# DLRM top tower: embedding lookups, pairwise dot products, three-layer MLP

A Trainium2 kernel in raw Bass, and a series of changes to it. Each change is traced through the code, then its result is given.

The batch of 512 rows is worked in four chunks of 128. Nine small tables are looked up as one-hot matmuls on the Tensor engine, with each table split into a `high` and a `low` part; the other 18 tables are gathered by indirect DMA and transposed through the two `tp` banks, in five groups per chunk. Per chunk the Tensor engine then forms dot products in `gram`, the Vector and Scalar engines copy them to `pairs` and `stage`, the Sync queue moves `stage` into `pairs` by DMA, and the matmuls of layers 1 and 2 follow one chunk behind, those of layer 3 two chunks behind. Layer 1 uses `acc[0]`, `acc[1]`, `gram[0]` and `gram[1]` for its four blocks, even blocks being read by the Vector engine and odd ones by the Scalar engine. Semaphore counts, computed by helpers such as `h1_done`, `h1_left` and `moved_count`, are what orders the engines.

## The inputs

The reference program's inputs, by name, type and shape:

~~~text
dense_ctx: float32 [512, 16]
ids: int32 [512, 27]
tbl_0: float32 [1250, 128]
tbl_1: float32 [12500, 128]
tbl_2: float32 [125000, 128]
tbl_3: float32 [1000, 128]
tbl_4: float32 [1000, 128]
tbl_5: float32 [1250, 128]
tbl_6: float32 [1250, 128]
tbl_7: float32 [1000, 128]
tbl_8: float32 [1000, 128]
tbl_9: float32 [1250, 128]
tbl_10: float32 [1250, 128]
tbl_11: float32 [12500, 128]
tbl_12: float32 [1000, 128]
tbl_13: float32 [1000, 128]
tbl_14: float32 [12500, 128]
tbl_15: float32 [12500, 128]
tbl_16: float32 [1000, 128]
tbl_17: float32 [1250, 128]
tbl_18: float32 [1250, 128]
tbl_19: float32 [1000, 128]
tbl_20: float32 [1000, 128]
tbl_21: float32 [1250, 128]
tbl_22: float32 [12500, 128]
tbl_23: float32 [1250, 128]
tbl_24: float32 [12500, 128]
tbl_25: float32 [1250, 128]
tbl_26: float32 [1000, 128]
W_top1: float32 [367, 512]
b_top1: float32 [512]
W_top2: float32 [512, 256]
b_top2: float32 [256]
W_top3: float32 [256, 1]
~~~

## The kernel

This version passes the check below.

~~~python
from contextlib import ExitStack
import concourse.bass as bass
from concourse import mybir
F32 = mybir.dt.float32
F32R = mybir.dt.float32r
I32 = mybir.dt.int32
U32 = mybir.dt.uint32
ALU = mybir.AluOpType
ACT = mybir.ActivationFunctionType
P = 128
QUAD = 32
QUADS = P // QUAD
BANK = 512
TGROUP = 4
PICK_ROWS = 8
ROWBUFS = 3
WARMUP = 12
TILES = 4
PICKED = (3, 4, 7, 8, 12, 13, 16, 19, 20)
def low_columns(features):
    return features - 1 - QUADS * TILES
def pair_place(lower, upper, features):
    low = low_columns(features)
    if upper > low:
        return (upper - low - 1) % QUADS, lower, (upper - low - 1) // QUADS
    return (upper - 1) // (TILES - 1), moved_row(features) + lower, (upper - 1) % (TILES - 1)
def moved_row(features):
    return features - 1 - QUADS
def slot_order(features):
    return list(PICKED) + [t for t in range(features) if t not in PICKED]
def dlrm_tower(nc, ids, ids_picked, dense, picked, gathered, w1, b1, w2, b2, w3, out):
    K = len(picked)
    F = K + len(gathered)
    CHUNKS = ids.shape[1]
    DROWS, B = dense.shape[1:]
    D = gathered[0].shape[1]
    H1 = w1.shape[2]
    H2 = w2.shape[2]
    OB1, OB2 = H1 // P, H2 // P
    PR = picked[0].shape[0] // PICK_ROWS
    BLOCKS = P // QUADS
    REGION = 2 * (BANK // P)
    REGIONS = BLOCKS // REGION
    assert D == P and B == CHUNKS * P == BANK and F <= QUAD - DROWS and OB1 == 4 and OB2 == 2
    LOW = low_columns(F)
    MOVED = moved_row(F)
    PER_QUADRANT = TILES - 1
    MOVES = -(-LOW // PER_QUADRANT)
    assert 0 < LOW <= QUADS * PER_QUADRANT and MOVED + LOW <= QUAD and CHUNKS == ROWBUFS + 1
    assert w1.shape[1] == TILES
    GROUPS = [(a, min(a + TGROUP, F)) for a in range(K, F, TGROUP)]
    NG = len(GROUPS)
    LASTK = PICK_ROWS - 1
    HALFK = PICK_ROWS // 2
    assert K >= TILES and K >= NG and NG % 2 == 1
    with ExitStack() as ctx:
        def sb(name, shape, dt=F32):
            return ctx.enter_context(nc.sbuf_tensor(name, shape, dt))
        def ps(name, shape):
            return ctx.enter_context(nc.psum_tensor(name, shape, F32))
        def sem(name):
            return ctx.enter_context(nc.semaphore(name))
        idx = sb("idx", [P, CHUNKS, F - K], I32)
        rows = sb("rows", [P, ROWBUFS, F - K, D])
        embT = sb("embT", [P, CHUNKS, BLOCKS, QUADS, QUAD])
        pairs = sb("pairs", [P, TILES, B])
        stage = sb("stage", [LOW, 2, LOW, P])
        ident = sb("ident", [P, P])
        w1_sb = sb("w1_sb", [P, TILES, H1])
        w2_sb = sb("w2_sb", [P, OB1, H2])
        w3_sb = sb("w3_sb", [P, OB2])
        b1_sb = sb("b1_sb", [P, OB1])
        b2_sb = sb("b2_sb", [P, OB2])
        zero = sb("zero", [P, 1])
        h1 = sb("h1", [P, 2, OB1, P])
        h2 = sb("h2", [P, 2, OB2, P])
        y_sb = sb("y_sb", [1, B])
        rownum = sb("rownum", [PR, PICK_ROWS])
        wanted = sb("wanted", [PR, 2, B], I32)
        table = sb("table", [PR, 2, PICK_ROWS, D])
        high = sb("high", [PR, 2, PICK_ROWS, D], F32R)
        low = sb("low", [PR, 2, PICK_ROWS, D], F32R)
        onehot = sb("onehot", [PR, 2, PICK_ROWS, B], F32R)
        last_negated = sb("last_negated", [PR, 1])
        one = sb("one", [PR, 1])
        off = sb("off", [PR, B])
        tp = [ps(f"tp{i}", [P, TGROUP, P]) for i in range(2)]
        gram = [ps(f"gram{i}", [P, REGION, P]) for i in range(2)]
        acc = [ps(f"acc{i}", [P, BANK]) for i in range(2)]
        s_ids = sem("s_ids")
        s_w1 = sem("s_w1")
        s_small = sem("s_small")
        s_dense = sem("s_dense")
        s_y = sem("s_y")
        s_rownum = sem("s_rownum")
        s_table = [sem(f"s_table{i}") for i in range(2)]
        s_wanted = [sem(f"s_wanted{i}") for i in range(2)]
        s_gath = [[sem(f"s_gath{c}_{q}") for q in range(NG)] for c in range(CHUNKS)]
        s_zeroident = sem("s_zeroident")
        s_zero = sem("s_zero")
        s_ident = sem("s_ident")
        s_padded = sem("s_padded")
        s_cleared = sem("s_cleared")
        s_onehot = sem("s_onehot")
        s_lasthot = sem("s_lasthot")
        s_consts = sem("s_consts")
        s_negated = sem("s_negated")
        s_off = sem("s_off")
        s_high = sem("s_high")
        s_low = sem("s_low")
        s_pick = sem("s_pick")
        s_pickout = sem("s_pickout")
        s_tp = sem("s_tp")
        s_emb = [sem(f"s_emb{i}") for i in range(2)]
        s_gram = sem("s_gram")
        s_pairs = [sem(f"s_pairs_{e}") for e in ("dve", "act")]
        s_moved = [sem(f"s_moved{i}") for i in range(2)]
        s_h1 = sem("s_h1")
        s_h1out = [sem(f"s_h1out{i}") for i in range(2)]
        s_h2 = sem("s_h2")
        s_h2out = [sem(f"s_h2out{i}") for i in range(2)]
        s_yacc = sem("s_yacc")
        s_yout = sem("s_yout")
        def h1_bank(o):
            return acc[o][:, 0:P] if o < 2 else gram[o - 2][:, 0, :]
        def emb_out(copy, n):
            a, b = GROUPS[n % NG]
            return copy(embT[:, n // NG, :, :, a:b].rearrange("d g s t -> d s g t"),
                        tp[n % 2][:, 0:b - a, :].rearrange("d t (s g) -> d s g t", s=QUADS))
        def pairs_out(copy, c, h, quadrants):
            for s in quadrants:
                b0 = s * BLOCKS + h * REGION
                rows_of = gram[h % 2][QUAD * s:QUAD * s + F]
                for j in range(QUADS):
                    at = s * (F - 1) + LOW + j
                    copy(pairs[QUAD * j:QUAD * j + F, :, c * P + b0:c * P + b0 + REGION],
                         rows_of[:, :, at:at + QUADS * (TILES - 1) + 1:QUADS].rearrange("p g r -> p r g"))
                last = copy(stage[:, c % 2, :, b0:b0 + REGION],
                            rows_of[0:LOW, :, s * (F - 1):s * (F - 1) + LOW].rearrange("p g r -> p r g"))
            return last
        H1_LAST = (2, 3, 0, 1)
        def h1_order(c):
            return H1_LAST if c == CHUNKS - 1 else tuple(range(OB1))
        def moved_count(c):
            return 16 * MOVES * (c // 2 + 1)
        def h1_done(c, o):
            return c * OB1 + h1_order(c).index(o) + 1
        def h1_left(c, o):
            return 2 * c + h1_order(c).index(o) // 2 + 1
        def h2_bank(c, o):
            return h1_bank(h1_order(c)[o])
        def y_bank(c):
            return acc[0][0:1, 0:P] if c < CHUNKS - 2 else tp[c % 2][0:1, 0, :]
        def groups_after(c, o):
            if c == 0:
                return range(NG + 2, 2 * NG)
            if c + 1 == CHUNKS:
                return []
            after = [range(0, 2), range(2, 3), range(3, 4), range(4, NG)][o]
            return [NG * (c + 1) + q for q in after]
        block = ctx.enter_context(nc.Block())
        @block.sync
        def _(sp):
            def load_picked(i):
                if i >= 2:
                    sp.wait_ge(s_onehot, (i - 1) * LASTK)
                    sp.wait_ge(s_lasthot, i - 1)
                sp.dma_start(wanted[:, i % 2, :],
                             ids_picked[i:i + 1, :].to_broadcast([PR, B])).then_inc(s_wanted[i % 2], 16)
                if i >= 2:
                    sp.wait_ge(s_low, i - 1)
                rows_of = picked[i].rearrange("(p k) d -> p k d", k=PICK_ROWS)
                cut = PR // 16 * 16
                for a, b in ((0, cut), (cut, PR)):
                    sp.dma_start(table[a:b, i % 2, :, :], rows_of[a:b]).then_inc(s_table[i % 2], 16)
            sp.dma_start(idx[:, :, :], ids).then_inc(s_ids, 16)
            load_picked(0)
            load_picked(1)
            sp.dma_start(w2_sb[:, :, :], w2).then_inc(s_small, 16)
            sp.dma_start(w3_sb[:, :], w3).then_inc(s_small, 16)
            sp.dma_start(b1_sb[:, :], b1).then_inc(s_small, 16)
            sp.dma_start(b2_sb[:, :], b2).then_inc(s_small, 16)
            for i in range(2, K):
                load_picked(i)
            sp.dma_start(w1_sb[:, :, :], w1).then_inc(s_w1, 16)
            sp.wait_ge(s_cleared, TILES)
            for j in range(QUADS):
                top = QUAD * (j + 1)
                sp.dma_start(pairs[top - DROWS:top, TILES - 1, :], dense[j]).then_inc(s_dense, 16)
            def store_y(c):
                sp.wait_ge(s_yout, c + 1)
                sp.dma_start(out[c], y_sb[0:1, c * P:(c + 1) * P]).then_inc(s_y, 16)
            for c in range(CHUNKS):
                for e in range(2):
                    sp.wait_ge(s_pairs[e], REGIONS * (c + 1))
                for j in range(MOVES):
                    u0, u1 = PER_QUADRANT * j, min(PER_QUADRANT * (j + 1), LOW)
                    sp.dma_start(pairs[QUAD * j + MOVED:QUAD * j + MOVED + u1, 0:u1 - u0, c * P:(c + 1) * P],
                                 stage[0:u1, c % 2, u0:u1, :]).then_inc(s_moved[c % 2], 16)
                if c > 0:
                    store_y(c - 1)
            store_y(CHUNKS - 1)
            sp.wait_ge(s_y, 16 * CHUNKS)
        @block.gpsimd
        def _(pool):
            nc.gpsimd.iota(rownum[:, :], base=0, pattern=[[1, PICK_ROWS]], channel_multiplier=PICK_ROWS,
                           allow_small_or_imprecise_dtypes=True).then_inc(s_rownum, 1)
            nc.gpsimd.iota(last_negated[:, :], base=-LASTK, pattern=[[0, 1]], channel_multiplier=-PICK_ROWS,
                           allow_small_or_imprecise_dtypes=True).then_inc(s_negated, 1)
            nc.gpsimd.memset(ident[:, :], 0.0).then_inc(s_zeroident, 1)
            pool.wait_ge(s_zeroident, 1)
            nc.gpsimd.affine_select(out=ident[:, :], in_=ident[:, :], compare_op=ALU.not_equal, fill=1.0,
                                    base=0, pattern=[[-1, P]], channel_multiplier=1).then_inc(s_ident, 1)
            pool.wait_ge(s_ids, 16)
            for c in range(CHUNKS):
                if c == ROWBUFS:
                    pool.wait_ge(s_tp, NG)
                for q, (a, b) in enumerate(GROUPS):
                    for t in range(a - K, b - K):
                        pool.indirect_dma_start(
                            rows[:, c % ROWBUFS, t, :], None, gathered[t],
                            bass.IndirectOffsetOnAxis(ap=idx[:, c, t:t + 1].bitcast(U32), axis=0),
                        ).then_inc(s_gath[c][q], 16)
        @block.tensor
        def _(pe):
            def pick(i):
                pe.wait_ge(s_high, i + 1)
                if i >= 2:
                    pe.wait_ge(s_pickout, i - 1)
                for k in range(HALFK):
                    pe.wait_ge(s_onehot, i * LASTK + k + 1)
                    nc.tensor.matmul(acc[i % 2][:, :], high[:, i % 2, k, :], onehot[:, i % 2, k, :],
                                     start=(k == 0), stop=False)
                pe.wait_ge(s_low, i + 1)
                for k in range(HALFK):
                    nc.tensor.matmul(acc[i % 2][:, :], low[:, i % 2, k, :], onehot[:, i % 2, k, :],
                                     start=False, stop=False)
                for k in (LASTK, *range(HALFK, LASTK)):
                    if k == LASTK:
                        pe.wait_ge(s_lasthot, i + 1)
                    else:
                        pe.wait_ge(s_onehot, i * LASTK + k + 1)
                    for part in (high, low):
                        last = nc.tensor.matmul(acc[i % 2][:, :], part[:, i % 2, k, :], onehot[:, i % 2, k, :],
                                                start=False, stop=(k == LASTK - 1 and part is low))
                last.then_inc(s_pick, 1)
            def transposes(n):
                c, q = n // NG, n % NG
                a, b = GROUPS[q]
                pe.wait_ge(s_gath[c][q], 16 * (b - a))
                if n >= 2:
                    pe.wait_ge(s_emb[n % 2], n // 2)
                for t in range(a, b):
                    last = nc.tensor.transpose(tp[n % 2][:, t - a, :], rows[:, c % ROWBUFS, t - K, :], ident[:, :])
                last.then_inc(s_tp, 1)
            def gram_region(c, h):
                n = c * REGIONS + h
                if h < 2 and c >= 2:
                    pe.wait_ge(s_h1out[h], h1_left(c - 2, 2 + h))
                if n >= 2:
                    for e in range(2):
                        pe.wait_ge(s_pairs[e], n - 1)
                for i in range(REGION):
                    four = embT[:, c, h * REGION + i, :, :]
                    last = nc.tensor.matmul(
                        gram[h % 2][:, i, 0:QUADS * (F - 1)].rearrange("p (s n) -> p s n", s=QUADS),
                        four.rearrange("d s n -> d (s n)"), four[:, :, 1:F], start=True, stop=True)
                last.then_inc(s_gram, 1)
            def layer1(c, o, tiles=range(TILES)):
                if tiles[0] == 0 and c < CHUNKS - 1 or tiles[0] == TILES - 1:
                    first = tiles[0]
                else:
                    first = None
                for r in tiles:
                    last = nc.tensor.matmul(h1_bank(o), w1_sb[:, r, o * P:(o + 1) * P],
                                            pairs[:, r, c * P:(c + 1) * P], start=(r == first),
                                            stop=(r == tiles[-1] and tiles[0] == 0))
                if tiles[0] == 0:
                    last.then_inc(s_h1, 1)
            def layer2(c):
                order = h1_order(c)
                for i in order:
                    pe.wait_ge(s_h1out[i % 2], h1_left(c, i))
                    for o in range(OB2):
                        if i == order[0] and o == 1:
                            pe.wait_ge(s_h1out[1], h1_left(c, order[1]))
                        last = nc.tensor.matmul(h2_bank(c, o), w2_sb[:, i, o * P:(o + 1) * P],
                                                h1[:, c % 2, i, :], start=(i == order[0]), stop=(i == order[-1]))
                        if i == order[-1]:
                            last.then_inc(s_h2, 1)
            def layer3(c):
                for i in range(OB2):
                    pe.wait_ge(s_h2out[i], c + 1)
                    last = nc.tensor.matmul(y_bank(c), w3_sb[:, i:i + 1], h2[:, c % 2, i, :],
                                            start=(i == 0), stop=(i == OB2 - 1))
                last.then_inc(s_yacc, 1)
            pe.wait_ge(s_ident, 1)
            for _ in range(WARMUP):
                nc.tensor.matmul(acc[1][:, 0:P], ident[:, :], ident[:, :], start=True, stop=True)
            for i in range(K):
                pick(i)
                if i < NG:
                    transposes(i)
            transposes(NG)
            transposes(NG + 1)
            pe.wait_ge(s_padded, 1)
            pe.wait_ge(s_pickout, K)
            for c in range(CHUNKS):
                for bank in range(2):
                    pe.wait_ge(s_emb[bank], (NG * (c + 1) + 1 - bank) // 2)
                for h in range(REGIONS):
                    gram_region(c, h)
                    if h == 0 and c >= 2:
                        layer3(c - 2)
                if c == 0:
                    for n in groups_after(c, None):
                        transposes(n)
                    continue
                if c == 1:
                    pe.wait_ge(s_w1, 16)
                    pe.wait_ge(s_small, 64)
                    pe.wait_ge(s_dense, 16 * QUADS)
                pe.wait_ge(s_moved[(c - 1) % 2], moved_count(c - 1))
                for o in range(OB1):
                    if o == 0 and c >= 2:
                        pe.wait_ge(s_yout, c - 1)
                    if o >= 2:
                        for e in range(2):
                            pe.wait_ge(s_pairs[e], REGIONS * c + o + 1)
                    layer1(c - 1, o)
                    for n in groups_after(c, o):
                        transposes(n)
                layer2(c - 1)
            c = CHUNKS - 1
            for o in H1_LAST:
                if o < 2:
                    pe.wait_ge(s_h2out[o], c)
                layer1(c, o, [TILES - 1])
            layer3(c - 1)
            pe.wait_ge(s_moved[c % 2], moved_count(c))
            for o in H1_LAST:
                layer1(c, o, range(TILES - 1))
            layer2(c)
            layer3(c)
        @block.vector
        def _(dve):
            def transposed(n):
                if n == NG or (n % 2 == 0 and n > NG):
                    dve.wait_ge(s_tp, n + 1)
                    emb_out(nc.vector.tensor_copy, n).then_inc(s_emb[n % 2], 1)
            def h1_block(c, o):
                dve.wait_ge(s_h1, h1_done(c, o))
                nc.vector.tensor_scalar(h1[:, c % 2, o, :], h1_bank(o), b1_sb[:, o:o + 1], 0.0,
                                        ALU.add, ALU.max).then_inc(s_h1out[0], 1)
            def h2_block(c):
                dve.wait_ge(s_h2, c * OB2 + 1)
                nc.vector.tensor_scalar(h2[:, c % 2, 0, :], h2_bank(c, 0), b2_sb[:, 0:1], 0.0,
                                        ALU.add, ALU.max).then_inc(s_h2out[0], 1)
            def y_row(c):
                dve.wait_ge(s_yacc, c + 1)
                nc.vector.tensor_copy(y_sb[0:1, c * P:(c + 1) * P], y_bank(c)).then_inc(s_yout, 1)
            nc.vector.memset(zero[:, :], 0.0).then_inc(s_zero, 1)
            nc.vector.memset(one[:, :], 1.0).then_inc(s_consts, 1)
            dve.wait_ge(s_rownum, 1)
            for i in range(K):
                dve.wait_ge(s_wanted[i % 2], 16 * (i // 2 + 1))
                if i >= 2:
                    dve.wait_ge(s_pick, i - 1)
                for k in range(LASTK):
                    if k == HALFK:
                        dve.wait_ge(s_high, i + 1)
                        nc.vector.tensor_tensor(low[:, i % 2], table[:, i % 2], high[:, i % 2].bitcast(F32),
                                                ALU.subtract).then_inc(s_low, 1)
                    nc.vector.tensor_scalar(onehot[:, i % 2, k, :], wanted[:, i % 2, :], rownum[:, k:k + 1],
                                            None, ALU.is_equal).then_inc(s_onehot, 1)
            transposed(NG)
            transposed(NG + 1)
            dve.wait_ge(s_cleared, TILES)
            dve.wait_ge(s_small, 64)
            for c in range(CHUNKS):
                if c >= 2:
                    h2_block(c - 2)
                    dve.wait_ge(s_moved[c % 2], moved_count(c - 2))
                for h in range(REGIONS):
                    dve.wait_ge(s_gram, c * REGIONS + h + 1)
                    pairs_out(nc.vector.tensor_copy, c, h, (0, 1)).then_inc(s_pairs[0], 1)
                    if h == 0 and c >= 2:
                        y_row(c - 2)
                for o in range(OB1) if c > 0 else [None]:
                    if c > 0 and o % 2 == 0:
                        h1_block(c - 1, o)
                    for n in groups_after(c, o):
                        transposed(n)
            c = CHUNKS - 1
            h2_block(c - 1)
            y_row(c - 1)
            h1_block(c, 2)
            h1_block(c, 0)
            h2_block(c)
            y_row(c)
        @block.scalar
        def _(act):
            def transposed(n):
                if n < NG or (n % 2 == 1 and n > NG):
                    act.wait_ge(s_tp, n + 1)
                    emb_out(nc.scalar.copy, n).then_inc(s_emb[n % 2], 1)
            def h1_block(c, o):
                act.wait_ge(s_h1, h1_done(c, o))
                nc.scalar.activation(h1[:, c % 2, o, :], h1_bank(o), ACT.Relu,
                                     bias=b1_sb[:, o:o + 1]).then_inc(s_h1out[1], 1)
            def h2_block(c):
                act.wait_ge(s_h2, c * OB2 + 2)
                nc.scalar.activation(h2[:, c % 2, 1, :], h2_bank(c, 1), ACT.Relu,
                                     bias=b2_sb[:, 1:2]).then_inc(s_h2out[1], 1)
            def split(i):
                act.wait_ge(s_table[i % 2], 32 * (i // 2 + 1))
                if i >= 2:
                    act.wait_ge(s_pick, i - 1)
                nc.scalar.copy(high[:, i % 2], table[:, i % 2]).then_inc(s_high, 1)
            def last_onehot(i):
                act.wait_ge(s_wanted[i % 2], 16 * (i // 2 + 1))
                if i >= 1:
                    act.wait_ge(s_lasthot, i)
                if i >= 2:
                    act.wait_ge(s_pick, i - 1)
                nc.scalar.activation(off[:, :], wanted[:, i % 2, :], ACT.Abs,
                                     bias=last_negated[:, :]).then_inc(s_off, 1)
                act.wait_ge(s_off, i + 1)
                nc.scalar.activation(onehot[:, i % 2, LASTK, :], off[:, :], ACT.Relu,
                                     bias=one[:, :], scale=-1.0).then_inc(s_lasthot, 1)
            act.wait_ge(s_zero, 1)
            pads = embT[:, :, :, :, F:QUAD].rearrange("d c g s n -> d (c g s) n")
            nc.scalar.copy(pads, zero[:, :].unsqueeze(2).to_broadcast(list(pads.shape))).then_inc(s_padded, 1)
            act.wait_ge(s_negated, 1)
            act.wait_ge(s_consts, 1)
            split(0)
            last_onehot(0)
            split(1)
            last_onehot(1)
            for i in range(K):
                if i < TILES:
                    nc.scalar.copy(pairs[:, i, :], zero[:, :].to_broadcast([P, B])).then_inc(s_cleared, 1)
                act.wait_ge(s_pick, i + 1)
                if i + 2 < K:
                    split(i + 2)
                nc.scalar.copy(embT[:, :, :, :, i].rearrange("d c g s -> d c s g"),
                               acc[i % 2][:, :].rearrange("d (c s g) -> d c s g", c=CHUNKS, s=QUADS),
                               ).then_inc(s_pickout, 1)
                if i + 2 < K:
                    last_onehot(i + 2)
                if i < NG:
                    transposed(i)
            act.wait_ge(s_cleared, TILES)
            act.wait_ge(s_small, 64)
            for c in range(CHUNKS):
                if c >= 2:
                    h2_block(c - 2)
                    act.wait_ge(s_moved[c % 2], moved_count(c - 2))
                for h in range(REGIONS):
                    act.wait_ge(s_gram, c * REGIONS + h + 1)
                    pairs_out(nc.scalar.copy, c, h, (2, 3)).then_inc(s_pairs[1], 1)
                for o in range(OB1) if c > 0 else [None]:
                    if c > 0 and o % 2 == 1:
                        h1_block(c - 1, o)
                    for n in groups_after(c, o):
                        transposed(n)
            c = CHUNKS - 1
            h2_block(c - 1)
            h1_block(c, 3)
            h1_block(c, 1)
            h2_block(c)
def kernel(**inputs):
    import numpy as np
    import concourse.bacc as bacc
    from concourse.bass_utils import run_bass_kernel_spmd
    ids, dense, w1 = inputs["ids"], inputs["dense_ctx"], inputs["W_top1"]
    B, F = ids.shape
    h1 = w1.shape[1]
    drows = dense.shape[1] // QUADS
    order = slot_order(F)
    slot_of = {t: n for n, t in enumerate(order)}
    placed = np.zeros((QUADS, QUAD, TILES, h1), w1.dtype)
    pair = 0
    for t in range(F):
        for u in range(t + 1, F):
            lower, upper = sorted((slot_of[t], slot_of[u]))
            placed[pair_place(lower, upper, F)] = w1[pair]
            pair += 1
    placed[:, QUAD - drows:, TILES - 1] = w1[pair:].reshape(QUADS, drows, h1)
    K = len(PICKED)
    laid = {
        "ids": ids[:, order[K:]].reshape(B // P, P, F - K).transpose(1, 0, 2),
        "ids_picked": ids[:, order[:K]].T,
        "dense": dense.T.reshape(QUADS, drows, B),
        "w1": placed.reshape(P, TILES, h1),
        "b1": inputs["b_top1"].reshape(-1, P).T,
        "w2": inputs["W_top2"].reshape(h1 // P, P, -1).transpose(1, 0, 2),
        "b2": inputs["b_top2"].reshape(-1, P).T,
        "w3": inputs["W_top3"].reshape(-1, P).T,
    }
    for t in range(F):
        laid[f"tbl_{t}"] = inputs[f"tbl_{t}"]
    nc = bacc.Bacc("TRN2", target_bir_lowering=False, num_devices=1)
    arrays, ap = {}, {}
    for name, a in laid.items():
        a = np.ascontiguousarray(a)
        arrays[f"in_{name}_dram"] = a
        ap[name] = nc.dram_tensor(f"in_{name}_dram", a.shape, mybir.dt.from_np(a.dtype), kind="ExternalInput").ap()
    out = nc.dram_tensor("out_y_dram", (B // P, 1, P), F32, kind="ExternalOutput").ap()
    tables = [ap[f"tbl_{t}"] for t in order]
    dlrm_tower(nc, ap["ids"], ap["ids_picked"], ap["dense"], tables[:K], tables[K:],
               ap["w1"], ap["b1"], ap["w2"], ap["b2"], ap["w3"], out)
    r = run_bass_kernel_spmd(nc, [arrays], core_ids=[0])
    return r.results[0]["out_y_dram"].reshape(B, 1)
~~~

## The check

Each version is built for the chip and then run in the instruction-level simulator with its race detector on. The run must end, and the outputs must be finite and agree with the reference within bounds. A version can fail by a data race (a PSUM bank conflict among them), a semaphore race, a deadlock, NaN or inf, wrong values, a read of memory that it has not written, or a refusal by the build. The simulator fills memory that was never written with NaN and refuses most reads of bytes that still belong to an earlier tile.

## Change 1, to the kernel above

~~~diff
--- before.py
+++ after.py
@@ -147,8 +147,6 @@
             return c * OB1 + h1_order(c).index(o) + 1
         def h1_left(c, o):
             return 2 * c + h1_order(c).index(o) // 2 + 1
-        def h2_bank(c, o):
-            return h1_bank(h1_order(c)[o])
         def y_bank(c):
             return acc[0][0:1, 0:P] if c < CHUNKS - 2 else tp[c % 2][0:1, 0, :]
         def groups_after(c, o):
@@ -277,17 +275,14 @@
                                             stop=(r == tiles[-1] and tiles[0] == 0))
                 if tiles[0] == 0:
                     last.then_inc(s_h1, 1)
-            def layer2(c):
-                order = h1_order(c)
-                for i in order:
-                    pe.wait_ge(s_h1out[i % 2], h1_left(c, i))
-                    for o in range(OB2):
-                        if i == order[0] and o == 1:
-                            pe.wait_ge(s_h1out[1], h1_left(c, order[1]))
-                        last = nc.tensor.matmul(h2_bank(c, o), w2_sb[:, i, o * P:(o + 1) * P],
-                                                h1[:, c % 2, i, :], start=(i == order[0]), stop=(i == order[-1]))
-                        if i == order[-1]:
-                            last.then_inc(s_h2, 1)
+            def layer2(c, o):
+                for i in h1_order(c):
+                    if o == 0:
+                        pe.wait_ge(s_h1out[i % 2], h1_left(c, i))
+                    last = nc.tensor.matmul(acc[o][:, 0:P], w2_sb[:, i, o * P:(o + 1) * P],
+                                            h1[:, c % 2, i, :], start=(i == h1_order(c)[0]),
+                                            stop=(i == h1_order(c)[-1]))
+                last.then_inc(s_h2, 1)
             def layer3(c):
                 for i in range(OB2):
                     pe.wait_ge(s_h2out[i], c + 1)
@@ -330,7 +325,8 @@
                     layer1(c - 1, o)
                     for n in groups_after(c, o):
                         transposes(n)
-                layer2(c - 1)
+                for o in range(OB2):
+                    layer2(c - 1, o)
             c = CHUNKS - 1
             for o in H1_LAST:
                 if o < 2:
@@ -340,7 +336,8 @@
             pe.wait_ge(s_moved[c % 2], moved_count(c))
             for o in H1_LAST:
                 layer1(c, o, range(TILES - 1))
-            layer2(c)
+            for o in range(OB2):
+                layer2(c, o)
             layer3(c)
         @block.vector
         def _(dve):
@@ -354,7 +351,7 @@
                                         ALU.add, ALU.max).then_inc(s_h1out[0], 1)
             def h2_block(c):
                 dve.wait_ge(s_h2, c * OB2 + 1)
-                nc.vector.tensor_scalar(h2[:, c % 2, 0, :], h2_bank(c, 0), b2_sb[:, 0:1], 0.0,
+                nc.vector.tensor_scalar(h2[:, c % 2, 0, :], acc[0][:, 0:P], b2_sb[:, 0:1], 0.0,
                                         ALU.add, ALU.max).then_inc(s_h2out[0], 1)
             def y_row(c):
                 dve.wait_ge(s_yacc, c + 1)
@@ -410,7 +407,7 @@
                                      bias=b1_sb[:, o:o + 1]).then_inc(s_h1out[1], 1)
             def h2_block(c):
                 act.wait_ge(s_h2, c * OB2 + 2)
-                nc.scalar.activation(h2[:, c % 2, 1, :], h2_bank(c, 1), ACT.Relu,
+                nc.scalar.activation(h2[:, c % 2, 1, :], acc[1][:, 0:P], ACT.Relu,
                                      bias=b2_sb[:, 1:2]).then_inc(s_h2out[1], 1)
             def split(i):
                 act.wait_ge(s_table[i % 2], 32 * (i // 2 + 1))
~~~

The change splits `layer2` into one pass per output block, accumulates both blocks in `acc[0]` and `acc[1]` for every chunk, and drops `h2_bank`. Two things are to be checked: whether each `acc` bank's layer-1 block has been read by `h1_block` before `layer2` first writes that bank, in both values of `h1_order`, and whether the `s_h2` increments still match the counts that both `h2_block` functions await.

For chunks 0 to 2 `h1_order` is (0, 1, 2, 3), and blocks 0 and 1 lie in `acc[0]` and `acc[1]`. `layer2(c, 0)` begins with block 0 behind `s_h1out[0]` at 2c + 1, posted when the Vector engine has read `acc[0]`. The pass for `acc[1]` comes after the waits for all four blocks.

For chunk 3 the order is (2, 3, 0, 1). The first two matmuls of `layer2(3, 0)` wait for `s_h1out[0]` at 7 and `s_h1out[1]` at 7, which blocks 2 and 3 post. They write `acc[0][:, 0:P]`, where layer-1 block 0 still lies. The Vector engine reads it in `h1_block(c, 0)`, behind `s_h1` at 15, and posts 8, a count awaited only before the third matmul.

`s_h2` still rises once per output block, block 0 first, so 2c + 1 and 2c + 2 fit. The unordered write and read of `acc[0]` remain: the Trainium skill's page "PSUM — Partial Sum Buffer" says such a collision is not arbitrated. This is a data race.

Verdict: it fails with a data race.

Result: the version failed with a data race.

~~~text
PsumBankConflict: PSUM bank conflict (core 0): DVE READ(acc0) and the earlier PE WRITE(acc0) both use PSUM bank 6, partitions 0-31, and nothing orders them: the earlier instruction is PE instruction #452 and engine DVE is only synchronized with PE instructions through #447. Two engines may not access one 2048-byte PSUM bank within the same 32-partition quadrant at the same time, reads included and whether or not their bytes overlap (here partitions 0-127 on PE and 0-127 on DVE): the bank is one single-ported RAM per partition and the hardware does not arbitrate. On trn2 the NEFF runs to completion and NRT reports TRAINIUM_NC_ERROR_TYPE_PSUM_COLLISION (NRT_EXEC_COMPLETED_WITH_ERR, code 1004), a colliding read can return corrupted data and a colliding Activation or DVE write is mostly dropped; measured for every pairing of a PE write, an Activation read or write and a DVE read or write in one block, clean across quadrants and across banks. Order the two with a semaphore wait, or put them on different banks. (neuron-cc's scheduler fences such pairs, in a pass concourse does not run; Tile serializes the accesses to each PSUM bank.)
[cut]
~~~

## Change 2, to the kernel above

~~~diff
--- before.py
+++ after.py
@@ -354,7 +354,7 @@
                                         ALU.add, ALU.max).then_inc(s_h1out[0], 1)
             def h2_block(c):
                 dve.wait_ge(s_h2, c * OB2 + 1)
-                nc.vector.tensor_scalar(h2[:, c % 2, 0, :], h2_bank(c, 0), b2_sb[:, 0:1], 0.0,
+                nc.vector.tensor_scalar(h2[:, c % 2, 0, :], acc[0][:, 0:P], b2_sb[:, 0:1], 0.0,
                                         ALU.add, ALU.max).then_inc(s_h2out[0], 1)
             def y_row(c):
                 dve.wait_ge(s_yacc, c + 1)
~~~

The change makes the Vector engine's `h2_block` read `acc[0][:, 0:P]` for every chunk in place of `h2_bank(c, 0)`. Two things are to be checked: whether `acc[0]` is the bank in which `layer2` accumulates output block 0 for every chunk, the last included, and whether the wait on `s_h2` orders this read after the last matmul that writes the bank read.

`layer2` writes `h2_bank(c, o)`, which is `h1_bank(h1_order(c)[o])`. For chunks 0, 1 and 2 the order begins with 0, so output block 0 lies in `acc[0]`, the bank now read. For chunk 3 `h1_order` returns `H1_LAST`, (2, 3, 0, 1), and block 0 accumulates in `h1_bank(2)`, which is `gram[0][:, 0, :]`. `acc[0]` then still holds the layer-1 sums of block 0 of chunk 3: `layer3(2)` and `layer3(3)` write `tp[0]` and `tp[1]`, so nothing replaces them.

The wait is for `s_h2` at `c * OB2 + 1`, that is 1, 3, 5 and 7. The last matmul of output block 0 posts that count, and matmuls complete in program order. For chunk 3 the last write of `acc[0]` is a layer-1 matmul, earlier still, so the read is ordered and meets no write.

The read is clean but takes the wrong sums. `h2[:, 1, 0, :]` receives layer-1 block 0 plus `b2_sb[:, 0:1]`, floored at zero, and `layer3(3)` carries it into output rows 384 to 511, which come out wrong.

Verdict: it gives wrong values.

Result: the version gave wrong values.

~~~text
output 0 (512, 1): relative error 4.694e-01 (under 2e-2 is asked for); farthest at (457, 0): 0.223452627658844 for -0.07968762516975403
~~~

## Change 3, to the kernel above

~~~diff
--- before.py
+++ after.py
@@ -52,6 +52,8 @@
     NG = len(GROUPS)
     LASTK = PICK_ROWS - 1
     HALFK = PICK_ROWS // 2
+    def low_after(i):
+        return HALFK if i > 0 else LASTK
     assert K >= TILES and K >= NG and NG % 2 == 1
     with ExitStack() as ctx:
         def sb(name, shape, dt=F32):
@@ -140,6 +142,10 @@
             return last
         H1_LAST = (2, 3, 0, 1)
         def h1_order(c):
+            if c == CHUNKS - 2:
+                return (early_block, *range(early_block))
+            return h2_order(c)
+        def h2_order(c):
             return H1_LAST if c == CHUNKS - 1 else tuple(range(OB1))
         def moved_count(c):
             return 16 * MOVES * (c // 2 + 1)
@@ -148,16 +154,21 @@
         def h1_left(c, o):
             return 2 * c + h1_order(c).index(o) // 2 + 1
         def h2_bank(c, o):
-            return h1_bank(h1_order(c)[o])
+            return h1_bank(h2_order(c)[o])
         def y_bank(c):
             return acc[0][0:1, 0:P] if c < CHUNKS - 2 else tp[c % 2][0:1, 0, :]
         def groups_after(c, o):
             if c == 0:
-                return range(NG + 2, 2 * NG)
+                return range(NG + 2 + o, min(NG + 3 + o, 2 * NG))
             if c + 1 == CHUNKS:
+                return []
+            if c + 2 == CHUNKS and o == OB1 - 1:
                 return []
             after = [range(0, 2), range(2, 3), range(3, 4), range(4, NG)][o]
             return [NG * (c + 1) + q for q in after]
+        late_group = CHUNKS * NG - 1
+        early_block = OB1 - 1
+        assert NG == 5 and 2 * NG - (NG + 2) <= REGIONS
         block = ctx.enter_context(nc.Block())
         @block.sync
         def _(sp):
@@ -312,16 +323,19 @@
                     gram_region(c, h)
                     if h == 0 and c >= 2:
                         layer3(c - 2)
+                    if c == 0:
+                        for n in groups_after(c, h):
+                            transposes(n)
                 if c == 0:
-                    for n in groups_after(c, None):
-                        transposes(n)
                     continue
                 if c == 1:
                     pe.wait_ge(s_w1, 16)
                     pe.wait_ge(s_small, 64)
                     pe.wait_ge(s_dense, 16 * QUADS)
                 pe.wait_ge(s_moved[(c - 1) % 2], moved_count(c - 1))
-                for o in range(OB1):
+                for o in h1_order(c - 1):
+                    if c == CHUNKS - 1 and o == early_block:
+                        continue
                     if o == 0 and c >= 2:
                         pe.wait_ge(s_yout, c - 1)
                     if o >= 2:
@@ -331,6 +345,10 @@
                     for n in groups_after(c, o):
                         transposes(n)
                 layer2(c - 1)
+                if c == CHUNKS - 2:
+                    transposes(late_group)
+                    pe.wait_ge(s_moved[c % 2], moved_count(c))
+                    layer1(c, early_block)
             c = CHUNKS - 1
             for o in H1_LAST:
                 if o < 2:
@@ -367,12 +385,12 @@
                 if i >= 2:
                     dve.wait_ge(s_pick, i - 1)
                 for k in range(LASTK):
-                    if k == HALFK:
+                    nc.vector.tensor_scalar(onehot[:, i % 2, k, :], wanted[:, i % 2, :], rownum[:, k:k + 1],
+                                            None, ALU.is_equal).then_inc(s_onehot, 1)
+                    if k + 1 == low_after(i):
                         dve.wait_ge(s_high, i + 1)
                         nc.vector.tensor_tensor(low[:, i % 2], table[:, i % 2], high[:, i % 2].bitcast(F32),
                                                 ALU.subtract).then_inc(s_low, 1)
-                    nc.vector.tensor_scalar(onehot[:, i % 2, k, :], wanted[:, i % 2, :], rownum[:, k:k + 1],
-                                            None, ALU.is_equal).then_inc(s_onehot, 1)
             transposed(NG)
             transposed(NG + 1)
             dve.wait_ge(s_cleared, TILES)
@@ -386,11 +404,16 @@
                     pairs_out(nc.vector.tensor_copy, c, h, (0, 1)).then_inc(s_pairs[0], 1)
                     if h == 0 and c >= 2:
                         y_row(c - 2)
-                for o in range(OB1) if c > 0 else [None]:
-                    if c > 0 and o % 2 == 0:
+                    if c == 0:
+                        for n in groups_after(c, h):
+                            transposed(n)
+                for o in h1_order(c - 1) if c > 0 else []:
+                    if o % 2 == 0:
                         h1_block(c - 1, o)
                     for n in groups_after(c, o):
                         transposed(n)
+                if c == CHUNKS - 2:
+                    transposed(late_group)
             c = CHUNKS - 1
             h2_block(c - 1)
             y_row(c - 1)
@@ -459,11 +482,17 @@
                 for h in range(REGIONS):
                     act.wait_ge(s_gram, c * REGIONS + h + 1)
                     pairs_out(nc.scalar.copy, c, h, (2, 3)).then_inc(s_pairs[1], 1)
-                for o in range(OB1) if c > 0 else [None]:
-                    if c > 0 and o % 2 == 1:
+                    if c == 0:
+                        for n in groups_after(c, h):
+                            transposed(n)
+                for o in h1_order(c - 1) if c > 0 else []:
+                    if o % 2 == 1 and (c, o) != (CHUNKS - 1, early_block):
                         h1_block(c - 1, o)
                     for n in groups_after(c, o):
                         transposed(n)
+                if c == CHUNKS - 2:
+                    transposed(late_group)
+                    h1_block(c, early_block)
             c = CHUNKS - 1
             h2_block(c - 1)
             h1_block(c, 3)
~~~

The change computes layer-1 block 3 of chunk `CHUNKS - 2` an iteration earlier, spreads chunk 1's transposes over gram regions, and moves the `low` subtraction. Two things are to be checked: whether `gram_region` waits on `s_h1out` until the early block has left `gram[1]`, and whether `layer2`, looping in `h1_order`, waits for `acc[0]` and `acc[1]` to be read before writing them.

The early block is `layer1(2, 3)`, written to `gram[1]` and read by the Scalar engine, which raises `s_h1out[1]` to 5. `gram_region(3, 1)` asks only for `h1_left(1, 3)` = 4. Before it, however, `layer3(1)` waits for `s_h2out[1]` at 2, posted by an `h2_block` that the Scalar engine issues after the early `h1_block`; its queue is a strict FIFO, so `gram[1]` has been read.

`layer2(2)` loops over `h1_order(2)` = (3, 0, 1, 2), while `h2_bank(2, 0)` is `acc[0]`. Its first matmul waits for `s_h1out[1]` at 5, long since posted, and writes `acc[0]` with `start=True`. Block 0 of chunk 2 lies there until the Vector engine's `h1_block`, behind `s_h1` at 10, reads it. The Tensor engine has asked for `s_pairs` only up to 15, so the Vector engine may still have region 3 to copy before that read.

The next matmul has the same fault on `acc[1]`: it waits for 5, where block 1 posts 6. The `acc[0]` write is issued first, and it races with the Vector engine's read.

Verdict: it fails with a data race.

Result: the version failed with a data race.

~~~text
PsumBankConflict: PSUM bank conflict (core 0): DVE READ(acc0) and the earlier PE WRITE(acc0) both use PSUM bank 6, partitions 0-31, and nothing orders them: the earlier instruction is PE instruction #425 and engine DVE is only synchronized with PE instructions through #416. Two engines may not access one 2048-byte PSUM bank within the same 32-partition quadrant at the same time, reads included and whether or not their bytes overlap (here partitions 0-127 on PE and 0-127 on DVE): the bank is one single-ported RAM per partition and the hardware does not arbitrate. On trn2 the NEFF runs to completion and NRT reports TRAINIUM_NC_ERROR_TYPE_PSUM_COLLISION (NRT_EXEC_COMPLETED_WITH_ERR, code 1004), a colliding read can return corrupted data and a colliding Activation or DVE write is mostly dropped; measured for every pairing of a PE write, an Activation read or write and a DVE read or write in one block, clean across quadrants and across banks. Order the two with a semaphore wait, or put them on different banks. (neuron-cc's scheduler fences such pairs, in a pass concourse does not run; Tile serializes the accesses to each PSUM bank.)
[cut]
~~~

## Change 4, to the kernel above

~~~diff
--- before.py
+++ after.py
@@ -410,7 +410,7 @@
                                      bias=b1_sb[:, o:o + 1]).then_inc(s_h1out[1], 1)
             def h2_block(c):
                 act.wait_ge(s_h2, c * OB2 + 2)
-                nc.scalar.activation(h2[:, c % 2, 1, :], h2_bank(c, 1), ACT.Relu,
+                nc.scalar.activation(h2[:, c % 2, 1, :], acc[1][:, 0:P], ACT.Relu,
                                      bias=b2_sb[:, 1:2]).then_inc(s_h2out[1], 1)
             def split(i):
                 act.wait_ge(s_table[i % 2], 32 * (i // 2 + 1))
~~~

The change makes the Scalar engine's `h2_block` read `acc[1][:, 0:P]` for every chunk in place of `h2_bank(c, 1)`. Two things are to be checked: whether the wait on `s_h2` orders this read after the last matmul that writes the bank read, and whether `acc[1]` is the bank in which `layer2` accumulates output block 1 for every chunk, the last included.

The Scalar engine waits for `s_h2` at `c * OB2 + 2`, that is 2, 4, 6 and 8. `layer2` posts two counts per chunk, the second from the last matmul of output block 1, and matmuls complete in program order. So every layer-2 write of the chunk is over. In chunk 3 `acc[1]` was last written by `layer1(c, 1, range(TILES - 1))`, earlier than that, and nothing writes it later. The read is ordered.

The bank is given by `h2_bank(c, 1)`, which is `h1_bank(h1_order(c)[1])`. For chunks 0, 1 and 2 the order is (0, 1, 2, 3), so this is `acc[1]`. For chunk 3 it is `H1_LAST`, (2, 3, 0, 1): output block 1 accumulates in `h1_bank(3)`, which is `gram[1][:, 0, :]`.

In chunk 3 the activation therefore takes the layer-1 sums of block 1, adds `b2_sb[:, 1:2]`, and stores the Relu in `h2[:, 1, 1, :]`. `layer3(3)` multiplies that by `w3_sb[:, 1:2]`, and output rows 384 to 511 have wrong values.

Verdict: it gives wrong values.

Result: the version gave wrong values.

~~~text
output 0 (512, 1): relative error 6.012e-01 (under 2e-2 is asked for); farthest at (390, 0): 0.4761461317539215 for 0.08453228324651718
~~~

## Change 5, to the kernel above

~~~diff
--- before.py
+++ after.py
@@ -52,6 +52,8 @@
     NG = len(GROUPS)
     LASTK = PICK_ROWS - 1
     HALFK = PICK_ROWS // 2
+    def low_after(i):
+        return HALFK if i > 0 else LASTK
     assert K >= TILES and K >= NG and NG % 2 == 1
     with ExitStack() as ctx:
         def sb(name, shape, dt=F32):
@@ -140,6 +142,10 @@
             return last
         H1_LAST = (2, 3, 0, 1)
         def h1_order(c):
+            if c == CHUNKS - 2:
+                return (early_block, *range(early_block))
+            return h2_order(c)
+        def h2_order(c):
             return H1_LAST if c == CHUNKS - 1 else tuple(range(OB1))
         def moved_count(c):
             return 16 * MOVES * (c // 2 + 1)
@@ -148,16 +154,21 @@
         def h1_left(c, o):
             return 2 * c + h1_order(c).index(o) // 2 + 1
         def h2_bank(c, o):
-            return h1_bank(h1_order(c)[o])
+            return h1_bank(h2_order(c)[o])
         def y_bank(c):
             return acc[0][0:1, 0:P] if c < CHUNKS - 2 else tp[c % 2][0:1, 0, :]
         def groups_after(c, o):
             if c == 0:
-                return range(NG + 2, 2 * NG)
+                return range(NG + 2 + o, min(NG + 3 + o, 2 * NG))
             if c + 1 == CHUNKS:
+                return []
+            if c + 2 == CHUNKS and o == OB1 - 1:
                 return []
             after = [range(0, 2), range(2, 3), range(3, 4), range(4, NG)][o]
             return [NG * (c + 1) + q for q in after]
+        late_group = CHUNKS * NG - 1
+        early_block = OB1 - 1
+        assert NG == 5 and 2 * NG - (NG + 2) <= REGIONS
         block = ctx.enter_context(nc.Block())
         @block.sync
         def _(sp):
@@ -256,7 +267,8 @@
             def gram_region(c, h):
                 n = c * REGIONS + h
                 if h < 2 and c >= 2:
-                    pe.wait_ge(s_h1out[h], h1_left(c - 2, 2 + h))
+                    before = c - 1 if (c, 2 + h) == (CHUNKS - 1, early_block) else c - 2
+                    pe.wait_ge(s_h1out[h], h1_left(before, 2 + h))
                 if n >= 2:
                     for e in range(2):
                         pe.wait_ge(s_pairs[e], n - 1)
@@ -278,7 +290,7 @@
                 if tiles[0] == 0:
                     last.then_inc(s_h1, 1)
             def layer2(c):
-                order = h1_order(c)
+                order = h2_order(c)
                 for i in order:
                     pe.wait_ge(s_h1out[i % 2], h1_left(c, i))
                     for o in range(OB2):
@@ -312,16 +324,19 @@
                     gram_region(c, h)
                     if h == 0 and c >= 2:
                         layer3(c - 2)
+                    if c == 0:
+                        for n in groups_after(c, h):
+                            transposes(n)
                 if c == 0:
-                    for n in groups_after(c, None):
-                        transposes(n)
                     continue
                 if c == 1:
                     pe.wait_ge(s_w1, 16)
                     pe.wait_ge(s_small, 64)
                     pe.wait_ge(s_dense, 16 * QUADS)
                 pe.wait_ge(s_moved[(c - 1) % 2], moved_count(c - 1))
-                for o in range(OB1):
+                for o in h1_order(c - 1):
+                    if c == CHUNKS - 1 and o == early_block:
+                        continue
                     if o == 0 and c >= 2:
                         pe.wait_ge(s_yout, c - 1)
                     if o >= 2:
@@ -331,6 +346,10 @@
                     for n in groups_after(c, o):
                         transposes(n)
                 layer2(c - 1)
+                if c == CHUNKS - 2:
+                    transposes(late_group)
+                    pe.wait_ge(s_moved[c % 2], moved_count(c))
+                    layer1(c, early_block)
             c = CHUNKS - 1
             for o in H1_LAST:
                 if o < 2:
@@ -367,12 +386,12 @@
                 if i >= 2:
                     dve.wait_ge(s_pick, i - 1)
                 for k in range(LASTK):
-                    if k == HALFK:
+                    nc.vector.tensor_scalar(onehot[:, i % 2, k, :], wanted[:, i % 2, :], rownum[:, k:k + 1],
+                                            None, ALU.is_equal).then_inc(s_onehot, 1)
+                    if k + 1 == low_after(i):
                         dve.wait_ge(s_high, i + 1)
                         nc.vector.tensor_tensor(low[:, i % 2], table[:, i % 2], high[:, i % 2].bitcast(F32),
                                                 ALU.subtract).then_inc(s_low, 1)
-                    nc.vector.tensor_scalar(onehot[:, i % 2, k, :], wanted[:, i % 2, :], rownum[:, k:k + 1],
-                                            None, ALU.is_equal).then_inc(s_onehot, 1)
             transposed(NG)
             transposed(NG + 1)
             dve.wait_ge(s_cleared, TILES)
@@ -386,11 +405,16 @@
                     pairs_out(nc.vector.tensor_copy, c, h, (0, 1)).then_inc(s_pairs[0], 1)
                     if h == 0 and c >= 2:
                         y_row(c - 2)
-                for o in range(OB1) if c > 0 else [None]:
-                    if c > 0 and o % 2 == 0:
+                    if c == 0:
+                        for n in groups_after(c, h):
+                            transposed(n)
+                for o in h1_order(c - 1) if c > 0 else []:
+                    if o % 2 == 0:
                         h1_block(c - 1, o)
                     for n in groups_after(c, o):
                         transposed(n)
+                if c == CHUNKS - 2:
+                    transposed(late_group)
             c = CHUNKS - 1
             h2_block(c - 1)
             y_row(c - 1)
@@ -459,11 +483,17 @@
                 for h in range(REGIONS):
                     act.wait_ge(s_gram, c * REGIONS + h + 1)
                     pairs_out(nc.scalar.copy, c, h, (2, 3)).then_inc(s_pairs[1], 1)
-                for o in range(OB1) if c > 0 else [None]:
-                    if c > 0 and o % 2 == 1:
+                    if c == 0:
+                        for n in groups_after(c, h):
+                            transposed(n)
+                for o in h1_order(c - 1) if c > 0 else []:
+                    if o % 2 == 1 and (c, o) != (CHUNKS - 1, early_block):
                         h1_block(c - 1, o)
                     for n in groups_after(c, o):
                         transposed(n)
+                if c == CHUNKS - 2:
+                    transposed(late_group)
+                    h1_block(c, early_block)
             c = CHUNKS - 1
             h2_block(c - 1)
             h1_block(c, 3)
~~~

The change computes layer-1 block 3 of chunk `CHUNKS - 2` early, gives `layer2` its own `h2_order`, spreads chunk 1's transposes over gram regions, and moves the `low` subtraction. Two things are to be checked: whether `gram_region` waits until the early block has left `gram[1]`, and whether the final `layer1` calls follow both engines' last `pairs_out`, with block 3's `s_pairs` wait skipped.

`layer1(2, 3)` fills `gram[1]` at the end of iteration 2, and the Scalar engine's `h1_block` there raises `s_h1out[1]` to 5. For `gram_region(3, 1)` `before` is 2, so the wait is `h1_left(2, 3)` = 5, exactly that read. It is reachable: `layer1(2, 3)` needs `s_moved[0]` at 128, which follows `s_pairs` at 12 on both engines and no region of chunk 3. `gram_region(3, 0)` keeps count 4, since block 2 is not early.

In iteration 3 block 2 waits for `s_pairs` at 15, and the wait for 16 is gone. `layer2(2)` loops over (0, 1, 2, 3) and waits for `s_h1out[0]` at 5 and `s_h1out[1]` at 6, posted by blocks 0 and 1. Each engine issues that `h1_block` after its four `pairs_out` calls of chunk 3, and both queues are strict FIFO. The same two waits free `acc[0]` and `acc[1]`, and the final `layer1` calls come later.

Groups 7, 8 and 9 each occur once in `groups_after(0, h)`, and `s_low` still rises once per table.

Verdict: it passes the check.

Result: the version passed the check.

## Change 6, on top of change 5

~~~diff
--- before.py
+++ after.py
@@ -143,7 +143,7 @@
         H1_LAST = (2, 3, 0, 1)
         def h1_order(c):
             if c == CHUNKS - 2:
-                return (early_block, *range(early_block))
+                return EARLY + tuple(o for o in range(OB1) if o not in EARLY)
             return h2_order(c)
         def h2_order(c):
             return H1_LAST if c == CHUNKS - 1 else tuple(range(OB1))
@@ -162,13 +162,13 @@
                 return range(NG + 2 + o, min(NG + 3 + o, 2 * NG))
             if c + 1 == CHUNKS:
                 return []
-            if c + 2 == CHUNKS and o == OB1 - 1:
-                return []
             after = [range(0, 2), range(2, 3), range(3, 4), range(4, NG)][o]
+            if c + 2 == CHUNKS:
+                after = [range(0, 1), range(1, 2), range(2, 3), range(0)][o]
             return [NG * (c + 1) + q for q in after]
-        late_group = CHUNKS * NG - 1
-        early_block = OB1 - 1
-        assert NG == 5 and 2 * NG - (NG + 2) <= REGIONS
+        EARLY = (3, 2, 1)
+        LATE = (None, CHUNKS * NG - 2, CHUNKS * NG - 1)
+        assert NG == 5 and NG - 2 <= REGIONS
         block = ctx.enter_context(nc.Block())
         @block.sync
         def _(sp):
@@ -267,7 +267,7 @@
             def gram_region(c, h):
                 n = c * REGIONS + h
                 if h < 2 and c >= 2:
-                    before = c - 1 if (c, 2 + h) == (CHUNKS - 1, early_block) else c - 2
+                    before = c - 1 if c == CHUNKS - 1 else c - 2
                     pe.wait_ge(s_h1out[h], h1_left(before, 2 + h))
                 if n >= 2:
                     for e in range(2):
@@ -322,7 +322,7 @@
                     pe.wait_ge(s_emb[bank], (NG * (c + 1) + 1 - bank) // 2)
                 for h in range(REGIONS):
                     gram_region(c, h)
-                    if h == 0 and c >= 2:
+                    if h == 0 and 2 <= c < CHUNKS - 1:
                         layer3(c - 2)
                     if c == 0:
                         for n in groups_after(c, h):
@@ -335,7 +335,7 @@
                     pe.wait_ge(s_dense, 16 * QUADS)
                 pe.wait_ge(s_moved[(c - 1) % 2], moved_count(c - 1))
                 for o in h1_order(c - 1):
-                    if c == CHUNKS - 1 and o == early_block:
+                    if c == CHUNKS - 1 and o in EARLY:
                         continue
                     if o == 0 and c >= 2:
                         pe.wait_ge(s_yout, c - 1)
@@ -347,9 +347,13 @@
                         transposes(n)
                 layer2(c - 1)
                 if c == CHUNKS - 2:
-                    transposes(late_group)
                     pe.wait_ge(s_moved[c % 2], moved_count(c))
-                    layer1(c, early_block)
+                    for o, n in zip(EARLY, LATE):
+                        layer1(c, o)
+                        if o == EARLY[0]:
+                            layer3(c - 1)
+                        if n is not None:
+                            transposes(n)
             c = CHUNKS - 1
             for o in H1_LAST:
                 if o < 2:
@@ -398,23 +402,31 @@
             dve.wait_ge(s_small, 64)
             for c in range(CHUNKS):
                 if c >= 2:
-                    h2_block(c - 2)
+                    if c < CHUNKS - 1:
+                        h2_block(c - 2)
                     dve.wait_ge(s_moved[c % 2], moved_count(c - 2))
                 for h in range(REGIONS):
                     dve.wait_ge(s_gram, c * REGIONS + h + 1)
                     pairs_out(nc.vector.tensor_copy, c, h, (0, 1)).then_inc(s_pairs[0], 1)
-                    if h == 0 and c >= 2:
+                    if h == 0 and 2 <= c < CHUNKS - 1:
                         y_row(c - 2)
                     if c == 0:
                         for n in groups_after(c, h):
                             transposed(n)
                 for o in h1_order(c - 1) if c > 0 else []:
-                    if o % 2 == 0:
+                    if o % 2 == 0 and not (c == CHUNKS - 1 and o in EARLY):
                         h1_block(c - 1, o)
                     for n in groups_after(c, o):
                         transposed(n)
                 if c == CHUNKS - 2:
-                    transposed(late_group)
+                    h2_block(c - 1)
+                    for o, n in zip(EARLY, LATE):
+                        if o % 2 == 0:
+                            h1_block(c, o)
+                        if o == EARLY[0]:
+                            y_row(c - 1)
+                        if n is not None:
+                            transposed(n)
             c = CHUNKS - 1
             h2_block(c - 1)
             y_row(c - 1)
@@ -478,7 +490,8 @@
             act.wait_ge(s_small, 64)
             for c in range(CHUNKS):
                 if c >= 2:
-                    h2_block(c - 2)
+                    if c < CHUNKS - 1:
+                        h2_block(c - 2)
                     act.wait_ge(s_moved[c % 2], moved_count(c - 2))
                 for h in range(REGIONS):
                     act.wait_ge(s_gram, c * REGIONS + h + 1)
@@ -487,13 +500,17 @@
                         for n in groups_after(c, h):
                             transposed(n)
                 for o in h1_order(c - 1) if c > 0 else []:
-                    if o % 2 == 1 and (c, o) != (CHUNKS - 1, early_block):
+                    if o % 2 == 1 and not (c == CHUNKS - 1 and o in EARLY):
                         h1_block(c - 1, o)
                     for n in groups_after(c, o):
                         transposed(n)
                 if c == CHUNKS - 2:
-                    transposed(late_group)
-                    h1_block(c, early_block)
+                    h2_block(c - 1)
+                    for o, n in zip(EARLY, LATE):
+                        if o % 2 == 1:
+                            h1_block(c, o)
+                        if n is not None:
+                            transposed(n)
             c = CHUNKS - 1
             h2_block(c - 1)
             h1_block(c, 3)
~~~

The change computes blocks 3, 2 and 1 of chunk `CHUNKS - 2` early, and moves the preceding chunk's `layer3` and the last two transpose groups among them. Two things are to be checked: whether the final `layer1` calls follow both engines' last `pairs_out`, and whether the moved `layer3` writes `acc[0]` only after `h2_block` has read it.

In iteration 3 the loop skips blocks 3, 2 and 1, and with them both `s_pairs` waits. The last such wait is in `gram_region(3, 3)`, for 14, which covers regions 0 and 1. `layer2(2)` then waits for `s_h1out[0]` at 6, posted by block 0, which the Vector engine reads after its four `pairs_out` calls. On `s_h1out[1]` it waits for 6 and 5, from blocks 1 and 3; the Scalar engine posted both in iteration 2, before any `pairs_out` of chunk 3.

So nothing orders the Scalar engine's `pairs_out` for regions 2 and 3 before `layer1(3, 2, [TILES - 1])`, the first final call. That matmul reads `pairs[:, 3, 384:512]`, which the copies may still be writing, and overwrites `gram[0]`, from which region 2 is copied. The `s_h2out` waits stand only before blocks 0 and 1, later in `H1_LAST`.

The moved `layer3(1)` waits for `s_h2out[0]` at 2, posted once `h2_block(1)` has read `acc[0]`, so that place holds. The read of `pairs` is a data race.

Verdict: it fails with a data race.

Result: the version failed with a data race.

~~~text
RaceCondition: Single-core race (core 0)
READ(pairs) without proper synchronization with prior op WRITE(pairs) which is Activation instruction #202, but this READ is only synchronized with Activation instructions through #201.
Prior Instruction I-1692 : ACT TensorCopy wait:S[s_gram]>=15 out=[dt.float32@pairs_set+464:[[2048, 27], [512, 4], [1, 8]]] in=[dt.float32@gram0_set+65598:[[1024, 27], [4, 4], [128, 8]]] 
Current Instruction I-1019 :  PE Matmult out=[dt.float32@gram0_set:[[1024, 128], [1, 128]]] in=[dt.float32@pairs_set+1920:[[2048, 128], [1, 128]], dt.float32@w1_sb_set+1792:[[2048, 128], [1, 128]]] start_tensor_calc=True stop_tensor_calc=False tile_size=(128, 128) tile_position=(0, 0) 
~~~

## Change 7, on top of change 5

~~~diff
--- before.py
+++ after.py
@@ -143,7 +143,7 @@
         H1_LAST = (2, 3, 0, 1)
         def h1_order(c):
             if c == CHUNKS - 2:
-                return (early_block, *range(early_block))
+                return EARLY + tuple(o for o in range(OB1) if o not in EARLY)
             return h2_order(c)
         def h2_order(c):
             return H1_LAST if c == CHUNKS - 1 else tuple(range(OB1))
@@ -154,21 +154,21 @@
         def h1_left(c, o):
             return 2 * c + h1_order(c).index(o) // 2 + 1
         def h2_bank(c, o):
-            return h1_bank(h2_order(c)[o])
+            return h1_bank(h1_order(c)[o])
         def y_bank(c):
             return acc[0][0:1, 0:P] if c < CHUNKS - 2 else tp[c % 2][0:1, 0, :]
         def groups_after(c, o):
             if c == 0:
-                return range(NG + 2 + o, min(NG + 3 + o, 2 * NG))
+                return range(NG + 2, 2 * NG)
             if c + 1 == CHUNKS:
                 return []
-            if c + 2 == CHUNKS and o == OB1 - 1:
-                return []
             after = [range(0, 2), range(2, 3), range(3, 4), range(4, NG)][o]
+            if c + 2 == CHUNKS:
+                after = [range(0, 1), range(1, 2), range(2, 3), range(0)][o]
             return [NG * (c + 1) + q for q in after]
-        late_group = CHUNKS * NG - 1
-        early_block = OB1 - 1
-        assert NG == 5 and 2 * NG - (NG + 2) <= REGIONS
+        EARLY = (3, 2, 1)
+        LATE = (None, CHUNKS * NG - 2, CHUNKS * NG - 1)
+        assert NG == 5 and NG - 2 <= REGIONS
         block = ctx.enter_context(nc.Block())
         @block.sync
         def _(sp):
@@ -267,7 +267,7 @@
             def gram_region(c, h):
                 n = c * REGIONS + h
                 if h < 2 and c >= 2:
-                    before = c - 1 if (c, 2 + h) == (CHUNKS - 1, early_block) else c - 2
+                    before = c - 1 if c == CHUNKS - 1 else c - 2
                     pe.wait_ge(s_h1out[h], h1_left(before, 2 + h))
                 if n >= 2:
                     for e in range(2):
@@ -322,7 +322,7 @@
                     pe.wait_ge(s_emb[bank], (NG * (c + 1) + 1 - bank) // 2)
                 for h in range(REGIONS):
                     gram_region(c, h)
-                    if h == 0 and c >= 2:
+                    if h == 0 and 2 <= c < CHUNKS - 1:
                         layer3(c - 2)
                     if c == 0:
                         for n in groups_after(c, h):
@@ -335,7 +335,7 @@
                     pe.wait_ge(s_dense, 16 * QUADS)
                 pe.wait_ge(s_moved[(c - 1) % 2], moved_count(c - 1))
                 for o in h1_order(c - 1):
-                    if c == CHUNKS - 1 and o == early_block:
+                    if c == CHUNKS - 1 and o in EARLY:
                         continue
                     if o == 0 and c >= 2:
                         pe.wait_ge(s_yout, c - 1)
@@ -347,10 +347,16 @@
                         transposes(n)
                 layer2(c - 1)
                 if c == CHUNKS - 2:
-                    transposes(late_group)
                     pe.wait_ge(s_moved[c % 2], moved_count(c))
-                    layer1(c, early_block)
+                    for o, n in zip(EARLY, LATE):
+                        layer1(c, o)
+                        if o == EARLY[0]:
+                            layer3(c - 1)
+                        if n is not None:
+                            transposes(n)
             c = CHUNKS - 1
+            for e in range(2):
+                pe.wait_ge(s_pairs[e], REGIONS * CHUNKS)
             for o in H1_LAST:
                 if o < 2:
                     pe.wait_ge(s_h2out[o], c)
@@ -398,23 +404,31 @@
             dve.wait_ge(s_small, 64)
             for c in range(CHUNKS):
                 if c >= 2:
-                    h2_block(c - 2)
+                    if c < CHUNKS - 1:
+                        h2_block(c - 2)
                     dve.wait_ge(s_moved[c % 2], moved_count(c - 2))
                 for h in range(REGIONS):
                     dve.wait_ge(s_gram, c * REGIONS + h + 1)
                     pairs_out(nc.vector.tensor_copy, c, h, (0, 1)).then_inc(s_pairs[0], 1)
-                    if h == 0 and c >= 2:
+                    if h == 0 and 2 <= c < CHUNKS - 1:
                         y_row(c - 2)
                     if c == 0:
                         for n in groups_after(c, h):
                             transposed(n)
                 for o in h1_order(c - 1) if c > 0 else []:
-                    if o % 2 == 0:
+                    if o % 2 == 0 and not (c == CHUNKS - 1 and o in EARLY):
                         h1_block(c - 1, o)
                     for n in groups_after(c, o):
                         transposed(n)
                 if c == CHUNKS - 2:
-                    transposed(late_group)
+                    h2_block(c - 1)
+                    for o, n in zip(EARLY, LATE):
+                        if o % 2 == 0:
+                            h1_block(c, o)
+                        if o == EARLY[0]:
+                            y_row(c - 1)
+                        if n is not None:
+                            transposed(n)
             c = CHUNKS - 1
             h2_block(c - 1)
             y_row(c - 1)
@@ -478,7 +492,8 @@
             act.wait_ge(s_small, 64)
             for c in range(CHUNKS):
                 if c >= 2:
-                    h2_block(c - 2)
+                    if c < CHUNKS - 1:
+                        h2_block(c - 2)
                     act.wait_ge(s_moved[c % 2], moved_count(c - 2))
                 for h in range(REGIONS):
                     act.wait_ge(s_gram, c * REGIONS + h + 1)
@@ -487,13 +502,17 @@
                         for n in groups_after(c, h):
                             transposed(n)
                 for o in h1_order(c - 1) if c > 0 else []:
-                    if o % 2 == 1 and (c, o) != (CHUNKS - 1, early_block):
+                    if o % 2 == 1 and not (c == CHUNKS - 1 and o in EARLY):
                         h1_block(c - 1, o)
                     for n in groups_after(c, o):
                         transposed(n)
                 if c == CHUNKS - 2:
-                    transposed(late_group)
-                    h1_block(c, early_block)
+                    h2_block(c - 1)
+                    for o, n in zip(EARLY, LATE):
+                        if o % 2 == 1:
+                            h1_block(c, o)
+                        if n is not None:
+                            transposed(n)
             c = CHUNKS - 1
             h2_block(c - 1)
             h1_block(c, 3)
~~~

The change computes three blocks of chunk `CHUNKS - 2` early, derives `h2_bank` from `h1_order`, alters `groups_after`, and adds a late `s_pairs` wait. Two things are to be checked: whether chunk 1's groups pass `transposes` and `transposed` once each, as `s_tp` and `s_emb` counts assume, and whether the `gram` banks `h2_bank` names are free when `layer2` writes them and kept until `h2_block` reads.

`groups_after(0, o)` again returns `range(NG + 2, 2 * NG)`, groups 7, 8 and 9, whatever `o` is. All three engines still call `groups_after(c, h)` inside the loop over four regions, so each group is passed four times. After region 0, `transposes(9)` fills `tp[1]` and brings `s_tp` to 10, on which the Scalar engine's `transposed(9)` waits before reading `tp[1]`.

`gram_region(0, 1)` has no `s_pairs` wait, as its `n` is 1. Then `transposes(7)` runs again and waits for `s_emb[1]` at 3, reached before its first pass. It writes `tp[1]` while `transposed(9)` may be reading it: a data race on that bank.

`h2_bank(2, o)` now names `gram[1]` and `gram[0]`. `layer2(2)` writes `gram[1]` with no wait for the Scalar engine's last `pairs_out`, since the new `s_pairs` wait stands after it; `layer1(3, 2, [TILES - 1])` then overwrites `gram[0]` with no wait for `h2_block(2)`. These faults lie in iteration 3 and after it, while the `tp[1]` race occurs in iteration 0 and is met first.

Verdict: it fails with a data race.

Result: the version failed with a data race.

~~~text
PsumBankConflict: PSUM bank conflict (core 0): Activation READ(tp1) and the earlier PE WRITE(tp1) both use PSUM bank 1, partitions 0-31, and nothing orders them: the earlier instruction is PE instruction #212 and engine Activation is only synchronized with PE instructions through #200. Two engines may not access one 2048-byte PSUM bank within the same 32-partition quadrant at the same time, reads included and whether or not their bytes overlap (here partitions 0-127 on PE and 0-127 on Activation): the bank is one single-ported RAM per partition and the hardware does not arbitrate. On trn2 the NEFF runs to completion and NRT reports TRAINIUM_NC_ERROR_TYPE_PSUM_COLLISION (NRT_EXEC_COMPLETED_WITH_ERR, code 1004), a colliding read can return corrupted data and a colliding Activation or DVE write is mostly dropped; measured for every pairing of a PE write, an Activation read or write and a DVE read or write in one block, clean across quadrants and across banks. Order the two with a semaphore wait, or put them on different banks. (neuron-cc's scheduler fences such pairs, in a pass concourse does not run; Tile serializes the accesses to each PSUM bank.)
[cut]
~~~
